# A change to a kernel

A Trainium2 kernel in Tile for eight cores. Each change is traced through the code before it is run; then its result is given, and at the end why.

## The inputs

From the reference program:

~~~python
kernel_name = 'mk_flamingo_gated_d1_seqx_r8_e5e71d'
~~~

The reference program's inputs, by name, type and shape, before any split over the cores:

~~~text
x: bfloat16 [32, 128, 128]
ctx_2048: bfloat16 [32, 128, 256]
mask_BxS2_fk1: bfloat16 [32, 128]
g_xattn: bfloat16 [1]
g_ffn: bfloat16 [1]
L0_xattn_W_src: bfloat16 [256, 256]
L0_xattn_b_src: bfloat16 [256]
L0_xattn_W_tgt: bfloat16 [128, 128]
L0_xattn_b_tgt: bfloat16 [128]
L0_xattn_W_out: bfloat16 [128, 256]
L0_xattn_b_out: bfloat16 [128]
L0_ffn_router_w: bfloat16 [8, 128]
L0_ffn_w1: bfloat16 [8, 128, 512]
L0_ffn_w2: bfloat16 [8, 512, 128]
~~~

## The kernel

This version passes the check below.

~~~python
import concourse.bass as bass
from concourse import mybir
BF = mybir.dt.bfloat16
F32 = mybir.dt.float32
I32 = mybir.dt.int32
AF = mybir.ActivationFunctionType
OP = mybir.AluOpType
AX = mybir.AxisListType
ALL = ("core_a", "core_b", "hbm")
NEG = -30000.0
NB = 4
def input_shard_spec():
    return {
        "x": (ALL, None, None),
        "ctx_2048": (ALL, None, None),
        "mask_BxS2_fk1": (ALL, None),
    }
def kernel(tc, ins, outs):
    nc = tc.nc
    out = outs[0][:, :, :]
    ins = {k: (v[:] if len(v.shape) == 1 else v[tuple(slice(None) for _ in v.shape)]) for k, v in ins.items()}
    with (
        tc.manual_schedule(),
        tc.sbuf_pool(name="const", bufs=1) as cp,
        tc.sbuf_pool(name="work", bufs=2) as wp,
    ):
        body(tc, nc, out, ins, cp, wp)
def body(tc, nc, out, ins, cp, wp):
    mm = nc.tensor.matmul
    tr = nc.tensor.transpose
    pools = {}
    def s1(dt=F32):
        return pools["a"].tile([128, 512 if dt == F32 else 1024], dt, name="s1", bufs=4)
    def sm(dt=F32):
        return pools["b"].tile([128, 512 if dt == F32 else 1024], dt, name="sm", bufs=4)
    def big():
        return pools["c"].tile([128, 8, 128], F32, name="big", bufs=2)
    x_all = cp.tile([128, 2, 2, 128], BF, name="x_all")
    x_sb = [x_all[:, g] for g in range(2)]
    ctx_sb = cp.tile([128, NB, 256], BF, name="ctx_sb")
    ws_sb = cp.tile([128, 2, 256], BF, name="ws_sb")
    wt_sb = cp.tile([128, 128], BF, name="wt_sb")
    wo_sb = cp.tile([128, 256], BF, name="wo_sb")
    rowsA = cp.tile([128, 128], BF, name="rowsA")
    rowsK = cp.tile([128, 128], BF, name="rowsK")
    rowsB = cp.tile([128, 128], BF, name="rowsB")
    dum = cp.tile([128, 128], BF, name="dum")
    ident = cp.tile([128, 128], BF, name="ident")
    hm8 = cp.tile([128, 8], BF, name="hm8")
    hmf = cp.tile([128, 8, 128], BF, name="hmf")
    ones = cp.tile([128, 128], BF, name="ones")
    epsc = cp.tile([128, 1], F32, name="epsc")
    mhalf = cp.tile([128, 2], F32, name="mhalf")
    w1_sb = [cp.tile([128, 2, 512], BF, name=f"w1_{i}") for i in range(4)]
    w2_sb = [cp.tile([128, 2, 4, 128], BF, name=f"w2_{i}") for i in range(4)]
    wsb = cp.tile([128, 512], BF, name="wsb")
    wtT = cp.tile([128, 128], BF, name="wtT")
    cT = cp.tile([128, 2, NB, 128], BF, name="cT")
    colA = cp.tile([128, 8], F32, name="colA")
    colK = cp.tile([128, 2], F32, name="colK")
    tmb = cp.tile([128, NB * 128], BF, name="tmb")
    mbias = cp.tile([128, NB], F32, name="mbias")
    KT = cp.tile([128, NB, 128], BF, name="KT")
    V = cp.tile([128, NB, 8, 17], BF, name="V")
    xnT = [cp.tile([128, 256], BF, name=f"xnT{g}") for g in range(2)]
    QT = [cp.tile([128, 256], BF, name=f"QT{g}") for g in range(2)]
    qe = [cp.tile([128, 8, 128], BF, name=f"qe{b}") for b in range(NB)]
    rwT = cp.tile([128, 8], BF, name="rwT")
    gt = cp.tile([128, 2], F32, name="gt")
    rowsG = cp.tile([128, 128], BF, name="rowsG")
    woG = cp.tile([128, 256], BF, name="woG")
    x2nT = [cp.tile([128, 256], BF, name=f"x2nT{g}") for g in range(2)]
    acc = [cp.tile([128, 2, 128], F32, name=f"acc{g}") for g in range(2)]
    cw = [cp.tile([128, 2, 8], F32, name=f"cw{g}") for g in range(2)]
    bad = cp.tile([128, 32], BF, name="bad")
    mine = [cp.tile([128, 260], BF, name="mine0"), cp.tile([128, 256], BF, name="mine1")]
    every = [cp.tile([128, 8, 260], BF, name="every0"), cp.tile([128, 8, 256], BF, name="every1")]
    unsafe = cp.tile([1, 1], I32, name="unsafe")
    nc.scalar.preload_act_table_set("natural_log_exp_and_others")
    nc.vector.memset(dum[:], 0.0)
    nc.vector.memset(rowsA[:], 0.0)
    nc.vector.memset(rowsK[:], 0.0)
    nc.vector.memset(rowsB[:], 0.0)
    nc.vector.memset(epsc[:], 1e-5)
    nc.vector.memset(mhalf[:], -0.5)
    nc.vector.memset(ones[:], 1.0)
    nc.sync.dma_start(
        out=x_all[:].rearrange("p g i d -> p g (i d)"),
        in_=ins["x"].rearrange("(g b) (q i) d -> (b q) g (i d)", g=2, i=2),
    )
    nc.sync.dma_start(out=ctx_sb[:], in_=ins["ctx_2048"].rearrange("b s f -> s b f"))
    nc.sync.dma_start(out=ws_sb[:], in_=ins["L0_xattn_W_src"].rearrange("(k o) f -> o k f", o=128))
    nc.sync.dma_start(out=rowsA[0:4, :], in_=ins["mask_BxS2_fk1"])
    nc.sync.dma_start(out=wt_sb[:], in_=ins["L0_xattn_W_tgt"])
    nc.sync.dma_start(out=rowsA[4:5, :], in_=ins["L0_xattn_b_tgt"].unsqueeze(0))
    nc.sync.dma_start(out=rowsK[0:2, :], in_=ins["L0_xattn_b_src"].rearrange("(k p) -> k p", p=128))
    nc.sync.dma_start(out=wo_sb[:], in_=ins["L0_xattn_W_out"])
    nc.sync.dma_start(out=rowsB[9:10, 0:1], in_=ins["g_xattn"].unsqueeze(0))
    nc.sync.dma_start(out=rowsB[9:10, 1:2], in_=ins["g_ffn"].unsqueeze(0))
    nc.sync.dma_start(out=rowsB[0:1, :], in_=ins["L0_xattn_b_out"].unsqueeze(0))
    nc.sync.dma_start(out=rowsB[1:9, :], in_=ins["L0_ffn_router_w"])
    for i in range(4):
        es = slice(2 * i, 2 * i + 2)
        nc.sync.dma_start(out=w1_sb[i][:], in_=ins["L0_ffn_w1"][es].rearrange("e d h -> d e h"))
        nc.sync.dma_start(out=w2_sb[i][:], in_=ins["L0_ffn_w2"][es].rearrange("e (p c) d -> p e c d", c=4))
    nc.gpsimd.memset(ident[:], 0.0)
    nc.gpsimd.affine_select(
        out=ident[:], in_=ident[:], compare_op=OP.not_equal, fill=1.0, base=0,
        pattern=[[-1, 128]], channel_multiplier=1,
    )
    nc.gpsimd.memset(hm8[:], 0.25)
    nc.gpsimd.affine_select(
        out=hm8[:], in_=hm8[:], compare_op=OP.is_ge, fill=0.0, base=0,
        pattern=[[-16, 8]], channel_multiplier=1,
    )
    nc.gpsimd.affine_select(
        out=hm8[:], in_=hm8[:], compare_op=OP.is_ge, fill=0.0, base=15,
        pattern=[[16, 8]], channel_multiplier=-1,
    )
    nc.gpsimd.memset(V[:, :, :, 16], 1.0)
    nc.gpsimd.memset(mine[0][:], 0.0)
    nc.scalar.copy(hmf[:], hm8[:].unsqueeze(2).broadcast_to([128, 8, 128]))
    def filler(n, t, w=512):
        for _ in range(n):
            mm(
                t[:, 0:w], dum[:], dum[:].unsqueeze(1).broadcast_to([128, w // 128, 128]),
                start=True, stop=True,
            )
    def stats(src0, src1, mv):
        sts = [wp.tile([128, 6], F32, name="st", bufs=4) for _ in range(2)]
        for st, src in zip(sts, (src0, src1)):
            nc.vector.bn_stats(st[:], src)
        for i in range(2):
            nc.vector.bn_aggr(mv[:, i, :], sts[i][:])
    def rstd_ln(mv):
        ln = wp.tile([128, 2], F32, name="ln")
        nc.scalar.activation(ln[:], mv[:, :, 1], AF.Ln, bias=epsc[:])
        return ln
    def rstd_act(mv):
        return rstd_exp(rstd_ln(mv))
    def rstd_exp(ln):
        rs = wp.tile([128, 2], F32, name="rs")
        nc.scalar.activation(rs[:], ln[:], AF.Exp, scale=-0.5)
        return rs
    def rstd_pool(mv):
        ve = wp.tile([128, 2], F32, name="ve")
        nc.vector.tensor_scalar_add(ve[:], mv[:, :, 1], 1e-5)
        rs = wp.tile([128, 2], F32, name="rs")
        nc.gpsimd.tensor_tensor(rs[:], ve[:], mhalf[:], op=OP.pow)
        return rs
    def ln1(g, eng):
        xn = wp.tile([128, 2, 128], BF, name="xn")
        for i in range(2):
            eng.tensor_scalar(
                xn[:, i, :], x_sb[g][:, i, :], mvs[g][:, i, 0:1], rss[g][:, i:i + 1], op0=OP.subtract, op1=OP.mult
            )
        return xn
    def ln1_T(g, xn):
        px = sm(BF)
        for i in range(2):
            tr(px[:, i * 128:(i + 1) * 128], xn[:, i, :], ident[:])
        return px
    def ln1_copy(g, px, copy):
        copy(
            xnT[g][:].rearrange("d (p i) -> d i p", i=2), px[:, 0:256].rearrange("d (i p) -> d i p", i=2)
        )
    def q_proj(g):
        pq = sm()
        mm(pq[:, 0:256], wtT[:], xnT[g][:], start=True, stop=True)
        return pq
    def q_evac(g, pq, i, n=1):
        r = slice(i * 128, (i + n) * 128)
        nc.vector.scalar_tensor_tensor(
            QT[g][:, r], pq[:, r], colA[:, 4:5], tmb[:, g * 256 + i * 128:g * 256 + (i + n) * 128],
            op0=OP.add, op1=OP.mult,
        )
    def q_expand(b, eng):
        g, i = divmod(b, 2)
        eng.tensor_tensor(
            qe[b][:], QT[g][:, i * 128:(i + 1) * 128].unsqueeze(1).broadcast_to([128, 8, 128]), hmf[:], op=OP.mult
        )
    def wsT(j, k):
        o = (j * 2 + k) * 128
        return wsb[:, o:o + 128]
    phase_b = tc.psum_pool(name="psb", bufs=4)
    pools["b"] = phase_b.__enter__()
    phase_a = tc.psum_pool(name="psa", bufs=4)
    pools["a"] = phase_a.__enter__()
    pd = s1()
    filler(6, pd)
    mvs = [wp.tile([128, 2, 2], F32, name=f"mv_{g}") for g in range(2)]
    rss = [None, None]
    stats(x_sb[0][:, 0, :], x_sb[0][:, 1, :], mvs[0])
    rss[0] = rstd_act(mvs[0])
    stats(x_sb[1][:, 0, :], x_sb[1][:, 1, :], mvs[1])
    filler(1, pd, 256)
    xn0 = ln1(0, nc.vector)
    ln_1 = rstd_ln(mvs[1])
    for j in range(2):
        pc = s1()
        for b in range(NB):
            mm(pc[:, b * 128:(b + 1) * 128], ctx_sb[:, b, j * 128:(j + 1) * 128], ident[:], start=True, stop=True)
        nc.scalar.copy(cT[:, j].rearrange("p b s -> p (b s)"), pc[:, 0:512])
        if j == 0:
            rss[1] = rstd_exp(ln_1)
    pw = s1(BF)
    for j in range(2):
        for k in range(2):
            o = (j * 2 + k) * 128
            tr(pw[:, o:o + 128], ws_sb[:, k, j * 128:(j + 1) * 128], ident[:])
    nc.vector.tensor_copy(wsb[:], pw[:, 0:512])
    px0 = ln1_T(0, xn0)
    ln1_copy(0, px0, nc.vector.tensor_copy)
    pt = sm(BF)
    tr(pt[:, 0:128], wt_sb[:], ident[:])
    nc.vector.tensor_copy(wtT[:], pt[:, 0:128])
    pm = sm()
    for b in range(NB):
        mm(pm[:, b * 128:(b + 1) * 128], ident[:, b:b + 1].broadcast_to([128, 128]), rowsA[:], start=True, stop=True)
    nc.scalar.copy(tmb[:], pm[:])
    pcol = sm(BF)
    tr(pcol[:, 0:128], rowsA[:], ident[:])
    tr(pcol[:, 128:256], rowsK[:], ident[:])
    nc.vector.tensor_copy(colA[:, 0:5], pcol[:, 0:5])
    nc.vector.tensor_copy(colK[:], pcol[:, 128:130])
    nc.gpsimd.tensor_scalar(mbias[:], colA[:, 0:4], 0.0, NEG, op0=OP.is_equal, op1=OP.mult)
    xn1 = ln1(1, nc.vector)
    pks = []
    for g in range(2):
        pk = s1()
        pks.append(pk)
        for j in range(2):
            mm(
                pk[:, 0:256], wsT(j, 0), cT[:, j, 2 * g:2 * g + 2].rearrange("p b s -> p (b s)"),
                start=(j == 0), stop=(j == 1),
            )
        if g == 0:
            pq = q_proj(0)
        nc.scalar.activation(
            KT[:, 2 * g:2 * g + 2, :].rearrange("p b s -> p (b s)"), pk[:, 0:256], AF.Identity, bias=colK[:, 0:1]
        )
    q_evac(0, pq, 0)
    q_expand(0, nc.vector)
    pv = sm()
    for b in range(NB):
        for j in range(2):
            mm(pv[:, b * 128:(b + 1) * 128], cT[:, j, b, :], wsT(j, 1), start=(j == 0), stop=(j == 1))
    nc.scalar.copy(V[:, :, :, 0:16], pv[:].rearrange("p (b h d) -> p b h d", b=NB, h=8))
    px1 = ln1_T(1, xn1)
    ln1_copy(1, px1, nc.scalar.copy)
    q_evac(0, pq, 1)
    q_expand(1, nc.vector)
    pg = sm()
    mm(pg[:, 0:2], ident[:, 9:10].broadcast_to([128, 128]), rowsB[:, 0:2], start=True, stop=True)
    nc.scalar.activation(gt[:], pg[:, 0:2], AF.Exp, scale=2.0)
    nc.vector.tensor_scalar_add(gt[:], gt[:], 1.0)
    phase_a.__exit__(None, None, None)
    phase_c = tc.psum_pool(name="psc", bufs=2, reuse_waits="tile")
    pools["c"] = phase_c.__enter__()
    def scores(b, nmT=None, selr=None):
        ST = big()
        for g in range(2):
            gs = slice(g * 4, g * 4 + 4)
            mm(ST[:, gs, :], KT[:, b, :], qe[b][:, gs, :], start=True, stop=nmT is None)
            if nmT is not None:
                for h in range(g * 4, g * 4 + 4):
                    mm(ST[:, h, :], selr[:, h, :], nmT[:], start=False, stop=(h % 4 == 3))
        return ST
    def probs(b, ST):
        P = wp.tile([128, 8, 128], BF, name="P", bufs=3)
        nc.scalar.activation(P[:], ST[:], AF.Exp, bias=mbias[:, b:b + 1])
        return P
    def weighted(b, P, pu):
        o = (b % 2) * 136
        for h in range(8):
            mm(pu[:, o + h * 17:o + h * 17 + 17], P[:, h, :], V[:, b, h, :], start=True, stop=True)
    def normalise(b, pu):
        o = (b % 2) * 136
        u3 = pu[:, o:o + 136].rearrange("p (h d) -> p h d", d=17)
        rd = wp.tile([128, 8], F32, name="rd")
        nc.vector.reciprocal(rd[:], u3[:, :, 16])
        un = wp.tile([128, 8, 16], BF, name="un")
        nc.vector.tensor_tensor(
            un[:], u3[:, :, 0:16], rd[:].unsqueeze(2).broadcast_to([128, 8, 16]), op=OP.mult
        )
        return un
    def guard(g, pu):
        u3 = pu[:, 0:272].rearrange("p (h d) -> p h d", d=17)
        cl = wp.tile([128, 16], F32, name="cl")
        nc.vector.tensor_scalar(cl[:], u3[:, :, 16], 1e30, 1e-30, op0=OP.min, op1=OP.max)
        nc.vector.tensor_tensor(bad[:, g * 16:g * 16 + 16], cl[:], u3[:, :, 16], op=OP.not_equal)
    def u_evac(b, pt, uT):
        r = slice((b % 2) * 128, (b % 2) * 128 + 128)
        nc.vector.tensor_scalar_add(uT[:, r], pt[:, r], colK[:, 1:2])
    def u_T(b, un, pt, uT):
        i = b % 2
        tr(pt[:, i * 128:(i + 1) * 128], un[:].rearrange("p h d -> p (h d)"), ident[:])
        u_evac(b, pt, uT)
    def resid(g):
        pa = sm()
        mm(pa[:, 0:256], ident[:], x_sb[g].rearrange("p i d -> p (i d)"), start=True, stop=False)
        mm(
            pa[:, 0:256], ident[:, 0:1].broadcast_to([128, 128]),
            rowsG[:].unsqueeze(1).broadcast_to([128, 2, 128]), start=False, stop=False,
        )
        for i in range(2):
            mm(pa[:, i * 128:i * 128 + 128], xnT[g][:, i::2], woG[:, 0:128], start=False, stop=False)
        return pa
    def project(g, pa, uT):
        for i in range(2):
            r = slice(i * 128, i * 128 + 128)
            mm(pa[:, r], uT[:, i::2], woG[:, 128:256], start=False, stop=(i == 1))
    def ln2_stats(g, pa):
        mv = wp.tile([128, 2, 2], F32, name="mv2")
        stats(pa[:, 0:128], pa[:, 128:256], mv)
        return mv
    def copy_acc(g, pa):
        nc.vector.tensor_copy(acc[g][:].rearrange("p i d -> p (i d)"), pa[:, 0:256])
    def ln2_norm(g, pa, mv, rs):
        x2n = wp.tile([128, 2, 128], BF, name="x2n")
        for i in range(2):
            nc.vector.tensor_scalar(
                x2n[:, i, :], pa[:, i * 128:i * 128 + 128], mv[:, i, 0:1], rs[:, i:i + 1],
                op0=OP.subtract, op1=OP.mult,
            )
        return x2n
    def x2_T(g, x2n, pt2):
        for i in range(2):
            r = slice(i * 128, (i + 1) * 128)
            if g == 0:
                mm(pt2[:, r], x2n[:, i, :], ident[:], start=True, stop=True)
            else:
                tr(pt2[:, r], x2n[:, i, :], ident[:])
        nc.vector.tensor_copy(x2nT[g][:], pt2[:, 0:256])
    def logits(g):
        pl = sm()
        for i in range(2):
            mm(pl[:, i * 8:i * 8 + 8], x2nT[g][:, i * 128:i * 128 + 128], rwT[:], start=True, stop=True)
        return pl
    def router(g, pl):
        lg = wp.tile([128, 2, 8], F32, name="lg")
        nc.vector.tensor_copy(lg[:].rearrange("p b e -> p (b e)"), pl[:, 0:16])
        m8 = wp.tile([128, 2, 8], F32, name="m8")
        dl = wp.tile([128, 2, 8], F32, name="dl")
        mr = wp.tile([128, 2, 8], F32, name="mr")
        for i in range(2):
            nc.vector.max(m8[:, i, :], lg[:, i, :])
        nc.vector.tensor_tensor(dl[:], lg[:], m8[:, :, 0:1].broadcast_to([128, 2, 8]), op=OP.subtract)
        th = wp.tile([128, 2, 8], F32, name="th")
        nc.scalar.activation(th[:], dl[:], AF.Tanh, scale=0.5)
        nc.gpsimd.memset(m8[:, :, 2:8], 3.0e38)
        yield
        for i in range(2):
            nc.vector.match_replace(mr[:, i, :], m8[:, i, :], lg[:, i, :], -3.0e38)
        den = wp.tile([128, 2, 8], F32, name="den")
        nc.vector.tensor_scalar(den[:], th[:], -1.0, 1.0, op0=OP.mult, op1=OP.add)
        sel = wp.tile([128, 2, 8], F32, name="sel")
        nc.vector.tensor_tensor(sel[:], mr[:], lg[:], op=OP.not_equal)
        nc.vector.reciprocal(den[:], den[:])
        ex = wp.tile([128, 2, 2, 8], F32, name="ex")
        yield
        nc.vector.scalar_tensor_tensor(ex[:, 0], th[:], 1.0, den[:], op0=OP.add, op1=OP.mult)
        nc.vector.tensor_tensor(ex[:, 1], ex[:, 0], sel[:], op=OP.mult)
        s1_ = wp.tile([128, 4], F32, name="s1")
        nc.vector.tensor_reduce(s1_[:], ex[:].rearrange("p k i e -> p (k i) e"), axis=AX.X, op=OP.add)
        s2 = wp.tile([128, 2], F32, name="s2")
        nc.vector.scalar_tensor_tensor(s2[:], s1_[:, 0:2], 1e-9, s1_[:, 2:4], op0=OP.mult, op1=OP.add)
        nc.vector.reciprocal(s2[:], s2[:])
        nc.vector.scalar_tensor_tensor(
            cw[g][:], ex[:, 1], gt[:, 1:2], s2[:].unsqueeze(2).broadcast_to([128, 2, 8]), op0=OP.mult, op1=OP.mult
        )
    def hb():
        return pools["d"].tile([128, 512], F32, name="hb", bufs=4)
    def mm1(g, e, hps=None):
        hs = []
        for k in range(2):
            hp = hps[k] if hps else hb()
            for c in range(2):
                mm(
                    hp[:, c * 256:c * 256 + 256], w1_sb[e // 2][:, e % 2, 2 * k + c::4], x2nT[g][:],
                    start=True, stop=True,
                )
            h = wp.tile([128, 2, 256], BF, name="hs", bufs=6)
            nc.scalar.activation(h[:].rearrange("p c t -> p (c t)"), hp[:], AF.Gelu)
            hs.append(h)
        return hs
    def mm2(g, e, hs):
        yp = sm()
        for i in range(2):
            for c in range(4):
                mm(
                    yp[:, i * 128:i * 128 + 128], hs[c // 2][:, c % 2, i * 128:i * 128 + 128],
                    w2_sb[e // 2][:, e % 2, c, :], start=(c == 0), stop=(c == 3),
                )
        return yp
    def combine(g, e, yp):
        for i in range(2):
            dst = mine[g][:, i * 128:i * 128 + 128] if e == 7 else acc[g][:, i, :]
            nc.vector.scalar_tensor_tensor(
                dst, yp[:, i * 128:i * 128 + 128], cw[g][:, i, e:e + 1], acc[g][:, i, :], op0=OP.mult, op1=OP.add
            )
    out_v = out.rearrange("(r g b) (q i) d -> g (b q) r (i d)", g=2, b=2, i=2)
    def send(g, dst):
        with tc.collective(replica_groups=[list(range(8))], shared_outs=[dst[:]], sems=1) as cc:
            (recv,) = cc.sems
            inc = cc.remote_dma_broadcast_einops(dst[:], mine[g][:], remote_sem=recv, repeat="R p f -> S p R f")
            cc.wait_inc(recv, inc, acquire=[dst[:]])
    def store(g, src):
        nc.sync.dma_start(out=out_v[g], in_=src[:, :, 0:256])
    ST0 = scores(0)
    P0 = probs(0, ST0)
    pq1 = q_proj(1)
    pwo = sm(BF)
    for j in range(2):
        tr(pwo[:, j * 128:128 + j * 128], wo_sb[:, j * 128:(j + 1) * 128], ident[:])
    tr(pwo[:, 256:384], rowsB[:], ident[:])
    ST1 = scores(1)
    P1 = probs(1, ST1)
    q_evac(1, pq1, 0, 2)
    nc.vector.reciprocal(gt[:], gt[:])
    q_expand(3, nc.gpsimd)
    q_expand(2, nc.vector)
    nc.vector.tensor_scalar(gt[:], gt[:], -2.0, 1.0, op0=OP.mult, op1=OP.add)
    nc.vector.tensor_scalar_mul(woG[:], pwo[:, 0:256], gt[:, 0:1])
    nc.vector.tensor_scalar_mul(rowsG[:], rowsB[:], gt[:, 0:1])
    puA = sm()
    filler(2, puA)
    weighted(0, P0, puA)
    un0 = normalise(0, puA)
    nc.vector.tensor_copy(rwT[:], pwo[:, 257:265])
    ST2 = scores(2)
    P2 = probs(2, ST2)
    ptA = sm(BF)
    uTA = wp.tile([128, 256], BF, name="uT")
    paA = resid(0)
    tr(ptA[:, 0:128], un0[:].rearrange("p h d -> p (h d)"), ident[:])
    weighted(1, P1, puA)
    ST3 = scores(3)
    P3 = probs(3, ST3)
    un1 = normalise(1, puA)
    u_evac(0, ptA, uTA)
    u_T(1, un1, ptA, uTA)
    project(0, paA, uTA)
    phase_c.__exit__(None, None, None)
    phase_d = tc.psum_pool(name="psd", bufs=4, reuse_waits="tile")
    pools["d"] = phase_d.__enter__()
    hp0 = [hb(), hb()]
    hp0f = hp0[0]
    puB = sm()
    weighted(2, P2, puB)
    filler(3, hp0f)
    mvA = ln2_stats(0, paA)
    rsA = rstd_act(mvA)
    nc.scalar.preload_act_table_set("gelu_and_others")
    un2 = normalise(2, puB)
    ptB = sm(BF)
    uTB = wp.tile([128, 256], BF, name="uT")
    x2nA = ln2_norm(0, paA, mvA, rsA)
    u_T(2, un2, ptB, uTB)
    weighted(3, P3, puB)
    filler(2, hp0f)
    x2_T(0, x2nA, hp0[1])
    copy_acc(0, paA)
    un3 = normalise(3, puB)
    hs = {(0, 0): mm1(0, 0, hp0)}
    paB = resid(1)
    tr(ptB[:, 128:256], un3[:].rearrange("p h d -> p (h d)"), ident[:])
    guard(0, puA)
    guard(1, puB)
    u_evac(3, ptB, uTB)
    nc.vector.tensor_reduce(mine[0][:, 258:259], bad[:], axis=AX.X, op=OP.max)
    hs[(0, 1)] = mm1(0, 1)
    plA = logits(0)
    project(1, paB, uTB)
    copy_acc(1, paB)
    rA = router(0, plA)
    next(rA)
    ypA = [mm2(0, 0, hs.pop((0, 0)))]
    hs[(0, 2)] = mm1(0, 2)
    mvB = ln2_stats(1, acc[1][:].rearrange("p i d -> p (i d)"))
    next(rA)
    rsB = rstd_pool(mvB)
    next(rA, None)
    ypA.append(mm2(0, 1, hs.pop((0, 1))))
    hs[(0, 3)] = mm1(0, 3)
    combine(0, 0, ypA[0])
    combine(0, 1, ypA[1])
    x2nB = ln2_norm(1, acc[1][:].rearrange("p i d -> p (i d)"), mvB, rsB)
    steps = [(g, e) for g in range(2) for e in range(8)]
    for n in range(2, 16):
        g, e = steps[n]
        yp = mm2(g, e, hs.pop((g, e)))
        if n + 2 < 16:
            hs[steps[n + 2]] = mm1(*steps[n + 2])
        combine(g, e, yp)
        if n == 4:
            pt2B = sm(BF)
            x2_T(1, x2nB, pt2B)
        if n == 5:
            plB = logits(1)
            rB = router(1, plB)
            next(rB)
        if n == 6:
            next(rB)
        if n == 7:
            next(rB, None)
        if n == 7:
            send(0, every[0])
            store(0, every[0])
        if n == 12:
            fl = wp.tile([128, 8], BF, name="fl")
            nc.vector.tensor_copy(fl[:], every[0][:, :, 258])
        if n == 13:
            pf = sm()
            mm(pf[:, 0:8], ones[:], fl[:], start=True, stop=True)
            nbad = cp.tile([1, 1], F32, name="nbad")
            nc.vector.tensor_reduce(nbad[:], pf[0:1, 0:8], axis=AX.X, op=OP.add)
            nc.vector.tensor_copy(unsafe[:], nbad[:])
    send(1, every[1])
    store(1, every[1])
    phase_d.__exit__(None, None, None)
    phase_b.__exit__(None, None, None)
    def safe_attention():
        mb2 = wp.tile([128, 4 * 128], BF, name="mb2", bufs=1)
        nc.vector.tensor_scalar(mb2[:], tmb[:], 0.0, NEG, op0=OP.is_equal, op1=OP.mult)
        selr = wp.tile([128, 8, 128], BF, name="selr", bufs=1)
        nc.gpsimd.memset(selr[:], 1.0)
        nc.gpsimd.affine_select(
            out=selr[:], in_=selr[:], compare_op=OP.is_equal, fill=0.0, base=0,
            pattern=[[-1, 8], [0, 128]], channel_multiplier=1,
        )
        for g in range(2):
            pu = sm()
            pt = sm(BF)
            uT = wp.tile([128, 256], BF, name="uT")
            for b in (2 * g, 2 * g + 1):
                S = big()
                for h in range(8):
                    mm(S[:, h, :], qe[b][:, h, :], KT[:, b, :], start=True, stop=True)
                Sm = wp.tile([128, 8, 128], F32, name="Sm", bufs=1)
                nc.vector.tensor_tensor(
                    Sm[:], S[:], mb2[:, b * 128:(b + 1) * 128].unsqueeze(1).broadcast_to([128, 8, 128]), op=OP.add
                )
                nm = wp.tile([128, 128], BF, name="nm", bufs=1)
                nc.vector.memset(nm[:], 0.0)
                nc.vector.tensor_reduce(nm[:, 0:8], Sm[:], axis=AX.X, op=OP.max, negate=True)
                pn = sm(BF)
                tr(pn[:, 0:128], nm[:], ident[:])
                nmT = wp.tile([128, 128], BF, name="nmT")
                nc.vector.tensor_copy(nmT[:], pn[:, 0:128])
                P = probs(b, scores(b, nmT, selr))
                weighted(b, P, pu)
                un = normalise(b, pu)
                u_T(b, un, pt, uT)
            pa = resid(g)
            project(g, pa, uT)
            copy_acc(g, pa)
            mv = ln2_stats(g, acc[g][:].rearrange("p i d -> p (i d)"))
            rs = rstd_pool(mv)
            x2n = ln2_norm(g, acc[g][:].rearrange("p i d -> p (i d)"), mv, rs)
            pt2 = sm()
            for i in range(2):
                mm(pt2[:, i * 128:(i + 1) * 128], x2n[:, i, :], ident[:], start=True, stop=True)
            nc.vector.tensor_copy(x2nT[g][:], pt2[:, 0:256])
    every_s = [cp.tile([128, 8, 260 if g == 0 else 256], BF, name=f"every_s{g}") for g in range(2)]
    flag = nc.values_load(unsafe[0:1, 0:1], min_val=0, max_val=1024)
    with tc.If(flag > 0, preferred_fallthrough_block=False):
        with tc.psum_pool(name="psb2", bufs=2) as pools["b"]:
            with tc.psum_pool(name="psc2", bufs=2) as pools["c"]:
                safe_attention()
            with tc.psum_pool(name="psd2", bufs=4) as pools["d"]:
                for g in range(2):
                    for _ in router(g, logits(g)):
                        pass
                    for e in range(8):
                        combine(g, e, mm2(g, e, mm1(g, e)))
                    send(g, every_s[g])
                    store(g, every_s[g])
~~~

## The check

Each version is built for the chip and then run in the instruction-level simulator with its race detector on. The run must end, and the outputs must be finite and agree with the reference within bounds. A version can fail by a data race, a semaphore race, a deadlock, NaN or inf, wrong values, a read of memory that it has not written, or a refusal by the build. The simulator fills memory that was never written with NaN and refuses most reads of bytes that still belong to an earlier tile. Tile gives a tile its slot at its first write; tiles of one tag take their slots in the order in which the code first writes them, while other ready work may be reordered; a deadlock over slots is found when the kernel is built.

## Change 1, to the kernel above

~~~diff
--- before.py
+++ after.py
@@ -46,8 +46,9 @@
     rowsB = cp.tile([128, 128], BF, name="rowsB")
     dum = cp.tile([128, 128], BF, name="dum")
     ident = cp.tile([128, 128], BF, name="ident")
-    hm8 = cp.tile([128, 8], BF, name="hm8")
-    hmf = cp.tile([128, 8, 128], BF, name="hmf")
+    par = cp.tile([128, 2], F32, name="par")
+    tmb = cp.tile([128, NB, 128], BF, name="tmb")
+    tmq = cp.tile([128, 2, 2, 2, 128], BF, name="tmq")
     ones = cp.tile([128, 128], BF, name="ones")
     epsc = cp.tile([128, 1], F32, name="epsc")
     mhalf = cp.tile([128, 2], F32, name="mhalf")
@@ -58,13 +59,11 @@
     cT = cp.tile([128, 2, NB, 128], BF, name="cT")
     colA = cp.tile([128, 8], F32, name="colA")
     colK = cp.tile([128, 2], F32, name="colK")
-    tmb = cp.tile([128, NB * 128], BF, name="tmb")
     mbias = cp.tile([128, NB], F32, name="mbias")
     KT = cp.tile([128, NB, 128], BF, name="KT")
     V = cp.tile([128, NB, 8, 17], BF, name="V")
     xnT = [cp.tile([128, 256], BF, name=f"xnT{g}") for g in range(2)]
-    QT = [cp.tile([128, 256], BF, name=f"QT{g}") for g in range(2)]
-    qe = [cp.tile([128, 8, 128], BF, name=f"qe{b}") for b in range(NB)]
+    QE = [cp.tile([128, 2, 2, 128], BF, name=f"QE{g}") for g in range(2)]
     rwT = cp.tile([128, 8], BF, name="rwT")
     gt = cp.tile([128, 2], F32, name="gt")
     rowsG = cp.tile([128, 128], BF, name="rowsG")
@@ -76,7 +75,6 @@
     mine = [cp.tile([128, 260], BF, name="mine0"), cp.tile([128, 256], BF, name="mine1")]
     every = [cp.tile([128, 8, 260], BF, name="every0"), cp.tile([128, 8, 256], BF, name="every1")]
     unsafe = cp.tile([1, 1], I32, name="unsafe")
-    nc.scalar.preload_act_table_set("natural_log_exp_and_others")
     nc.vector.memset(dum[:], 0.0)
     nc.vector.memset(rowsA[:], 0.0)
     nc.vector.memset(rowsK[:], 0.0)
@@ -89,11 +87,16 @@
         in_=ins["x"].rearrange("(g b) (q i) d -> (b q) g (i d)", g=2, i=2),
     )
     nc.sync.dma_start(out=ctx_sb[:], in_=ins["ctx_2048"].rearrange("b s f -> s b f"))
+    nc.sync.dma_start(
+        out=tmb[:].rearrange("p b t -> p (b t)"),
+        in_=ins["mask_BxS2_fk1"].rearrange("b t -> (b t)").unsqueeze(0).broadcast_to([128, NB * 128]),
+    )
+    nc.scalar.dma_start(out=rowsA[0:4, :], in_=ins["mask_BxS2_fk1"])
+    nc.scalar.dma_start(out=rowsA[4:5, :], in_=ins["L0_xattn_b_tgt"].unsqueeze(0))
+    nc.scalar.dma_start(out=rowsK[0:2, :], in_=ins["L0_xattn_b_src"].rearrange("(k p) -> k p", p=128))
+    nc.scalar.preload_act_table_set("natural_log_exp_and_others")
     nc.sync.dma_start(out=ws_sb[:], in_=ins["L0_xattn_W_src"].rearrange("(k o) f -> o k f", o=128))
-    nc.sync.dma_start(out=rowsA[0:4, :], in_=ins["mask_BxS2_fk1"])
     nc.sync.dma_start(out=wt_sb[:], in_=ins["L0_xattn_W_tgt"])
-    nc.sync.dma_start(out=rowsA[4:5, :], in_=ins["L0_xattn_b_tgt"].unsqueeze(0))
-    nc.sync.dma_start(out=rowsK[0:2, :], in_=ins["L0_xattn_b_src"].rearrange("(k p) -> k p", p=128))
     nc.sync.dma_start(out=wo_sb[:], in_=ins["L0_xattn_W_out"])
     nc.sync.dma_start(out=rowsB[9:10, 0:1], in_=ins["g_xattn"].unsqueeze(0))
     nc.sync.dma_start(out=rowsB[9:10, 1:2], in_=ins["g_ffn"].unsqueeze(0))
@@ -108,18 +111,17 @@
         out=ident[:], in_=ident[:], compare_op=OP.not_equal, fill=1.0, base=0,
         pattern=[[-1, 128]], channel_multiplier=1,
     )
-    nc.gpsimd.memset(hm8[:], 0.25)
-    nc.gpsimd.affine_select(
-        out=hm8[:], in_=hm8[:], compare_op=OP.is_ge, fill=0.0, base=0,
-        pattern=[[-16, 8]], channel_multiplier=1,
-    )
-    nc.gpsimd.affine_select(
-        out=hm8[:], in_=hm8[:], compare_op=OP.is_ge, fill=0.0, base=15,
-        pattern=[[16, 8]], channel_multiplier=-1,
-    )
+    nc.vector.tensor_reduce(par[:, 0:1], ident[:].rearrange("p (i k d) -> p k i d", k=2, d=16)[:, 0], axis=AX.XY, op=OP.add)
+    nc.gpsimd.tensor_scalar(par[:, 1:2], par[:, 0:1], -0.25, 0.25, op0=OP.mult, op1=OP.add)
+    nc.gpsimd.tensor_scalar_mul(par[:, 0:1], par[:, 0:1], 0.25)
     nc.gpsimd.memset(V[:, :, :, 16], 1.0)
     nc.gpsimd.memset(mine[0][:], 0.0)
-    nc.scalar.copy(hmf[:], hm8[:].unsqueeze(2).broadcast_to([128, 8, 128]))
+    for g in range(2):
+        for k in range(2):
+            nc.gpsimd.tensor_scalar_mul(
+                tmq[:, g, k].rearrange("p i t -> p (i t)"),
+                tmb[:, 2 * g:2 * g + 2].rearrange("p i t -> p (i t)"), par[:, k:k + 1],
+            )
     def filler(n, t, w=512):
         for _ in range(n):
             mm(
@@ -168,19 +170,13 @@
         pq = sm()
         mm(pq[:, 0:256], wtT[:], xnT[g][:], start=True, stop=True)
         return pq
-    def q_evac(g, pq, i, n=1):
-        r = slice(i * 128, (i + n) * 128)
+    def q_evac(g, pq, i):
         nc.vector.scalar_tensor_tensor(
-            QT[g][:, r], pq[:, r], colA[:, 4:5], tmb[:, g * 256 + i * 128:g * 256 + (i + n) * 128],
-            op0=OP.add, op1=OP.mult,
-        )
-    def q_expand(b, eng):
-        g, i = divmod(b, 2)
-        eng.tensor_tensor(
-            qe[b][:], QT[g][:, i * 128:(i + 1) * 128].unsqueeze(1).broadcast_to([128, 8, 128]), hmf[:], op=OP.mult
+            QE[g][:, :, i, :], pq[:, i * 128:i * 128 + 128].unsqueeze(1).broadcast_to([128, 2, 128]), colA[:, 4:5],
+            tmq[:, g, :, i, :], op0=OP.add, op1=OP.mult,
         )
     def wsT(j, k):
-        o = (j * 2 + k) * 128
+        o = (k * 2 + j) * 128
         return wsb[:, o:o + 128]
     phase_b = tc.psum_pool(name="psb", bufs=4)
     pools["b"] = phase_b.__enter__()
@@ -196,75 +192,74 @@
     filler(1, pd, 256)
     xn0 = ln1(0, nc.vector)
     ln_1 = rstd_ln(mvs[1])
-    for j in range(2):
+    def ctx_T(g):
         pc = s1()
-        for b in range(NB):
-            mm(pc[:, b * 128:(b + 1) * 128], ctx_sb[:, b, j * 128:(j + 1) * 128], ident[:], start=True, stop=True)
-        nc.scalar.copy(cT[:, j].rearrange("p b s -> p (b s)"), pc[:, 0:512])
-        if j == 0:
-            rss[1] = rstd_exp(ln_1)
+        for j in range(2):
+            for i in range(2):
+                o = (j * 2 + i) * 128
+                mm(
+                    pc[:, o:o + 128], ctx_sb[:, 2 * g + i, j * 128:(j + 1) * 128], ident[:], start=True, stop=True
+                )
+        nc.scalar.copy(cT[:, :, 2 * g:2 * g + 2, :], pc[:].rearrange("p (j b s) -> p j b s", j=2, b=2))
+    def k_proj(g, pk):
+        for j in range(2):
+            mm(
+                pk[:, 0:256], wsT(j, 0), cT[:, j, 2 * g:2 * g + 2].rearrange("p b s -> p (b s)"),
+                start=(j == 0), stop=(j == 1),
+            )
+    def k_evac(g, pk):
+        nc.scalar.activation(
+            KT[:, 2 * g:2 * g + 2, :].rearrange("p b s -> p (b s)"), pk[:, 0:256], AF.Identity, bias=colK[:, 0:1]
+        )
+    ctx_T(0)
+    rss[1] = rstd_exp(ln_1)
     pw = s1(BF)
-    for j in range(2):
-        for k in range(2):
-            o = (j * 2 + k) * 128
-            tr(pw[:, o:o + 128], ws_sb[:, k, j * 128:(j + 1) * 128], ident[:])
-    nc.vector.tensor_copy(wsb[:], pw[:, 0:512])
-    px0 = ln1_T(0, xn0)
-    ln1_copy(0, px0, nc.vector.tensor_copy)
+    ctx_T(1)
     pt = sm(BF)
     tr(pt[:, 0:128], wt_sb[:], ident[:])
     nc.vector.tensor_copy(wtT[:], pt[:, 0:128])
-    pm = sm()
-    for b in range(NB):
-        mm(pm[:, b * 128:(b + 1) * 128], ident[:, b:b + 1].broadcast_to([128, 128]), rowsA[:], start=True, stop=True)
-    nc.scalar.copy(tmb[:], pm[:])
+    px0 = ln1_T(0, xn0)
+    for k in range(2):
+        for j in range(2):
+            o = (k * 2 + j) * 128
+            tr(pw[:, o:o + 128], ws_sb[:, k, j * 128:(j + 1) * 128], ident[:])
+    ln1_copy(0, px0, nc.vector.tensor_copy)
+    nc.vector.tensor_copy(wsb[:], pw[:, 0:512])
     pcol = sm(BF)
     tr(pcol[:, 0:128], rowsA[:], ident[:])
     tr(pcol[:, 128:256], rowsK[:], ident[:])
     nc.vector.tensor_copy(colA[:, 0:5], pcol[:, 0:5])
     nc.vector.tensor_copy(colK[:], pcol[:, 128:130])
     nc.gpsimd.tensor_scalar(mbias[:], colA[:, 0:4], 0.0, NEG, op0=OP.is_equal, op1=OP.mult)
+    pkA = s1()
+    s1()
+    pq = q_proj(0)
+    k_proj(0, pkA)
+    k_evac(0, pkA)
+    q_evac(0, pq, 0)
+    q_evac(0, pq, 1)
     xn1 = ln1(1, nc.vector)
-    pks = []
-    for g in range(2):
-        pk = s1()
-        pks.append(pk)
-        for j in range(2):
-            mm(
-                pk[:, 0:256], wsT(j, 0), cT[:, j, 2 * g:2 * g + 2].rearrange("p b s -> p (b s)"),
-                start=(j == 0), stop=(j == 1),
-            )
-        if g == 0:
-            pq = q_proj(0)
-        nc.scalar.activation(
-            KT[:, 2 * g:2 * g + 2, :].rearrange("p b s -> p (b s)"), pk[:, 0:256], AF.Identity, bias=colK[:, 0:1]
-        )
-    q_evac(0, pq, 0)
-    q_expand(0, nc.vector)
-    pv = sm()
+    pkB = sm()
+    k_proj(1, pkB)
+    k_evac(1, pkB)
+    pv = s1()
     for b in range(NB):
         for j in range(2):
             mm(pv[:, b * 128:(b + 1) * 128], cT[:, j, b, :], wsT(j, 1), start=(j == 0), stop=(j == 1))
     nc.scalar.copy(V[:, :, :, 0:16], pv[:].rearrange("p (b h d) -> p b h d", b=NB, h=8))
-    px1 = ln1_T(1, xn1)
-    ln1_copy(1, px1, nc.scalar.copy)
-    q_evac(0, pq, 1)
-    q_expand(1, nc.vector)
-    pg = sm()
-    mm(pg[:, 0:2], ident[:, 9:10].broadcast_to([128, 128]), rowsB[:, 0:2], start=True, stop=True)
-    nc.scalar.activation(gt[:], pg[:, 0:2], AF.Exp, scale=2.0)
-    nc.vector.tensor_scalar_add(gt[:], gt[:], 1.0)
     phase_a.__exit__(None, None, None)
     phase_c = tc.psum_pool(name="psc", bufs=2, reuse_waits="tile")
     pools["c"] = phase_c.__enter__()
     def scores(b, nmT=None, selr=None):
         ST = big()
-        for g in range(2):
-            gs = slice(g * 4, g * 4 + 4)
-            mm(ST[:, gs, :], KT[:, b, :], qe[b][:, gs, :], start=True, stop=nmT is None)
-            if nmT is not None:
-                for h in range(g * 4, g * 4 + 4):
-                    mm(ST[:, h, :], selr[:, h, :], nmT[:], start=False, stop=(h % 4 == 3))
+        for i in range(4):
+            r = slice(32 * i, 32 * i + 32)
+            mm(
+                ST[:, 2 * i:2 * i + 2, :], KT[r, b, :], QE[b // 2][r, :, b % 2, :], start=True, stop=nmT is None
+            )
+        if nmT is not None:
+            for h in range(8):
+                mm(ST[:, h, :], selr[:, h, :], nmT[:], start=False, stop=(h % 4 == 3))
         return ST
     def probs(b, ST):
         P = wp.tile([128, 8, 128], BF, name="P", bufs=3)
@@ -409,18 +404,23 @@
         nc.sync.dma_start(out=out_v[g], in_=src[:, :, 0:256])
     ST0 = scores(0)
     P0 = probs(0, ST0)
+    px1 = ln1_T(1, xn1)
+    ln1_copy(1, px1, nc.vector.tensor_copy)
+    ST1 = scores(1)
+    pg = sm()
+    mm(pg[:, 0:2], ident[:, 9:10].broadcast_to([128, 128]), rowsB[:, 0:2], start=True, stop=True)
+    nc.scalar.activation(gt[:], pg[:, 0:2], AF.Exp, scale=2.0)
+    P1 = probs(1, ST1)
     pq1 = q_proj(1)
+    q_evac(1, pq1, 0)
+    q_evac(1, pq1, 1)
+    nc.vector.tensor_scalar_add(gt[:], gt[:], 1.0)
+    nc.vector.reciprocal(gt[:], gt[:])
+    nc.vector.tensor_scalar(gt[:], gt[:], -2.0, 1.0, op0=OP.mult, op1=OP.add)
     pwo = sm(BF)
     for j in range(2):
         tr(pwo[:, j * 128:128 + j * 128], wo_sb[:, j * 128:(j + 1) * 128], ident[:])
     tr(pwo[:, 256:384], rowsB[:], ident[:])
-    ST1 = scores(1)
-    P1 = probs(1, ST1)
-    q_evac(1, pq1, 0, 2)
-    nc.vector.reciprocal(gt[:], gt[:])
-    q_expand(3, nc.gpsimd)
-    q_expand(2, nc.vector)
-    nc.vector.tensor_scalar(gt[:], gt[:], -2.0, 1.0, op0=OP.mult, op1=OP.add)
     nc.vector.tensor_scalar_mul(woG[:], pwo[:, 0:256], gt[:, 0:1])
     nc.vector.tensor_scalar_mul(rowsG[:], rowsB[:], gt[:, 0:1])
     puA = sm()
@@ -522,7 +522,7 @@
     phase_b.__exit__(None, None, None)
     def safe_attention():
         mb2 = wp.tile([128, 4 * 128], BF, name="mb2", bufs=1)
-        nc.vector.tensor_scalar(mb2[:], tmb[:], 0.0, NEG, op0=OP.is_equal, op1=OP.mult)
+        nc.vector.tensor_scalar(mb2[:], tmb[:].rearrange('p b t -> p (b t)'), 0.0, NEG, op0=OP.is_equal, op1=OP.mult)
         selr = wp.tile([128, 8, 128], BF, name="selr", bufs=1)
         nc.gpsimd.memset(selr[:], 1.0)
         nc.gpsimd.affine_select(
@@ -536,7 +536,8 @@
             for b in (2 * g, 2 * g + 1):
                 S = big()
                 for h in range(8):
-                    mm(S[:, h, :], qe[b][:, h, :], KT[:, b, :], start=True, stop=True)
+                    r = slice(h // 2 * 32, h // 2 * 32 + 32)
+                    mm(S[:, h, :], QE[g][r, h % 2, b % 2, :], KT[r, b, :], start=True, stop=True)
                 Sm = wp.tile([128, 8, 128], F32, name="Sm", bufs=1)
                 nc.vector.tensor_tensor(
                     Sm[:], S[:], mb2[:, b * 128:(b + 1) * 128].unsqueeze(1).broadcast_to([128, 8, 128]), op=OP.add
~~~

### Trace

1. The diff in order.
 - Tiles: `hm8`, `hmf`, `QT`, `qe` go; `par` [128,2] F32, `tmq` [128,2,2,2,128] and `QE` [128,2,2,128] arrive; `tmb` becomes [128,NB,128].
 - Loads: `tmb` by broadcast DMA; `rowsA` and `rowsK` on the scalar queue; the table preload moves after them.
 - Setup: `par` from `ident`, then `tmq` on gpsimd.
 - `q_evac` writes `QE`; `q_expand` goes; `wsT` index becomes `(k * 2 + j) * 128`.
 - Context transposes split by g; `pkB` moves to tag `sm`, `pv` to `s1`; a bare `s1()` appears.
 - `scores`: four matmuls on 32-row slices into `ST`.
 - The px1, pg, pq1 and gate lines move after `phase_c` opens.
 - `safe_attention`: `mb2` view, per-head matmuls on 32 rows.

2. Does the new `tmb` hold what `pm` gave? The old path selected row b of `rowsA` into all partitions. The DMA reads the [4,128] mask as 512 elements, broadcast to 128 partitions, and lands [128,512], so `tmb[p,b,t]` = mask[b,t]. The destination names each element once; only the source repeats. This closes. `rowsA[0:4]` and `rowsA[4:5]` still come after the vector memset in code, and Tile tracks that WAW. Readers of `rowsA` and `rowsK` (`pcol`) come later.

3. Is `par` right? `ident` viewed as "p k i d" and taken at k=0 is [128,4,16], whose columns are 0-15, 32-47, 64-79, 96-111. The sum is 1 at p=0 and p=40, and 0 at p=16 and p=127. Output is F32. Then `par[:,1:2]` = 0.25 − 0.25·par0, giving 0 at p=0 and 0.25 at p=16; only afterwards is `par[:,0:1]` scaled in place. The vector reduce precedes both gpsimd reads through a tracked dependency. The gpsimd operands are SBUF, and each core reads its own partitions.

4. `tmq[:, g, k]` is [128,2,128], flattened to 256, from `tmb[:, 2g:2g+2]`, times 0 or 0.25, exact in bf16. All four (g,k) pairs are written before `q_evac`. In `q_evac`, g=0, i=0: out `QE[0][:, :, 0, :]` is [128,2,128], in0 is PSUM broadcast over k, in1 is `tmq[:, 0, :, 0, :]`, the scalar is SBUF. One PSUM tensor input is allowed. The value is (q+bias)·mask·0.25 on the parity's rows, matching the old `QT`·`hmf`.

5. Weights: `pw` stores block (k,j) at (k·2+j)·128 and `wsT` reads there: block (1,0) at 256 both ways. `pc` holds (j,i) at (j·2+i)·128, and the copy unfolds "(j b s)" into `cT[:, :, 2g:2g+2, :]`. For g=1 it fills b=2,3. `pkA` needs only b=0,1, and `pv` reads all b after both copies.

6. Tag slots. `s1` first writes run pd, pc0, pc1, pw, pkA, pv; four slots, so pkA reuses pd's, whose last writer is the filler, and pv reuses pc0's, already copied. The bare `s1()` is never written, so it gets no slot. `sm` runs pt, px0, pcol, pq | pkB, px1, pg, pq1 | pwo, puA. pkB waits for pt's copy to `wtT`; px1 for px0's copy; pg for both `pcol` reads; pq1 for both `q_evac(0,...)` reads. Each of these is issued earlier and depends on nothing later. No cycle over slots appears.

7. Gate: `gt` goes Exp, +1, reciprocal, then −2x+1, in that order and before `woG`. `xnT[1]` is written by `ln1_copy(1, ...)` before `q_proj(1)`. `QE[1]` is complete before `scores(2)`. This holds.

8. `scores(0)` by hand. `ST` is [128,8,128] F32, 4096 bytes per partition: heads 0-3 fill one 2 KiB bank, heads 4-7 the next.
 - i=0: rows 0-31, `ST[:, 0:2]`, bytes 0-1023, first bank.
 - i=1: rows 32-63, `ST[:, 2:4]`, bytes 1024-2047, first bank.
 - i=2: rows 64-95, second bank.
 - i=3: rows 96-127, second bank.
 Values: rows 32i to 32i+31 hold heads 2i and 2i+1, and parity k leaves one head's 16 rows, so head 2i+k is right.

9. Is anything ordering i=0 against i=1? With K=32 and operands starting at partitions 0 and 32, the two matmuls lie in different row groups. The Trainium skill's tensor engine page says such matmuls run concurrently, starting about 4 ns apart. Each streams 256 columns, so they overlap for nearly the whole stream. Both write all 128 partitions of one bank.

10. Does queue order or Tile close that? The Trainium skill's PSUM page says that different row tiles cannot access one PSUM bank at the same time, that software must synchronise them, and that a measured pair on one bank and quadrant raises the collision error. Tile gives two TensorE instructions queue order only, which is not enough across row tiles. Between i=0 and i=1 the loop has no instruction of another engine and no wait, and both write the one tile `ST`. In-order completion does not keep their writes apart. The old code used all 128 rows in both matmuls, one bank each, so the exposure is new. The pair i=2, i=3 repeats it, as do `scores(1)`, `scores(2)` and `scores(3)`.

11. The safe branch. With `nmT` given, i=0 sets start on the first bank, then i=1 sets start on the same bank and clears the bits of heads 0-1. The later `start=False` matmul onto head 0 then overwrites its scores instead of adding; heads 4-5 suffer likewise. On a chip that gives wrong values, but only if `flag > 0`. In the normal path each region is written once with start, so the cleared bits cost nothing there. The per-head matmuls into `S` also put two row tiles in each bank.

12. Weighing. The mask, parity, layout and slot changes close. The unordered row-tile writes into one bank occur in the first `scores` call, on every schedule and before any output, whereas the accumulation fault needs the guarded branch. The remaining doubt is whether the detector counts writes of a single engine as a conflict; if it does not, the normal path's values are right. The forecast is a PSUM bank conflict between the i=0 and i=1 matmuls of `scores(0)`, reported as a race.

Verdict before the run: it fails with a data race (chance of passing: 34 in 100).

### Result

The version failed with a data race.

~~~text
concourse.bass_interp.WorkerRaceCondition: Worker process crashed during simulation: 1 (exit code 1), 2 (exit code 1), 3 (exit code 1), 4 (exit code 1), 5 (exit code 1), 6 (exit code 1), 7 (exit code 1), 8 (exit code 1)
Worker 1 raised bass_rust.PsumBankConflict: PSUM bank conflict (core 0): PE WRITE(big_296) and the earlier PE WRITE(big_296) both use PSUM bank 4, partitions 0-31, and nothing orders them: the earlier instruction is PE instruction #76 and engine PE is only synchronized with PE instructions through #54. PSUM collision: two Tensor Engine matmuls from different row tiles (stationary operands at SBUF partitions 0 and 32, tiling mode 32x128) write the same PSUM bank quadrant (partitions 0-127 and 0-127) without ordering. The PE array runs different row tiles of one tiling mode concurrently; on trn2 [cut]
Prior Instruction I-297 :  PE Matmult wait:S[DVE_88]>=24 out=[dt.float32@big_296_set:[[1024, 128], [1, 256]]] in=[dt.bfloat16@QE0_136_set:[[512, 32], [256, 2], [1, 128]], dt.bfloat16@KT_132_set:[[512, 32], [1, 128]]] start_tensor_calc=True stop_tensor_calc=True tile_size=(32, 128) tile_position=(0, 0) ldweights=False  layer=timed_kernel
Current Instruction I-298 :  PE Matmult out=[dt.float32@big_296_set+256:[[1024, 128], [1, 256]]] in=[dt.bfloat16@QE0_136_set+16384:[[512, 32], [256, 2], [1, 128]], dt.bfloat16@KT_132_set+16384:[[512, 32], [1, 128]]] start_tensor_calc=True stop_tensor_calc=True tile_size=(32, 128) tile_position=(32, 0) ldweights=False  layer=timed_kernel
Prior Instruction Traceback:
File "kernel.py", line 27, in kernel
body(tc, nc, out, ins, cp, wp)
File "kernel.py", line 405, in body
ST0 = scores(0)
File "kernel.py", line 257, in scores
mm(
~~~

## Trying a fix

Steps 9 and 10 found this. I-297 and I-298 are the i=0 and i=1 matmuls of `scores(0)`, at positions (0, 0) and (32, 0), both in `big_296`, bank 4. Each row tile needs its own bank; step 11's `ST` and `S` writes need the same.

~~~diff
--- before.py
+++ after.py
@@ -35,5 +35,5 @@
         return pools["b"].tile([128, 512 if dt == F32 else 1024], dt, name="sm", bufs=4)
     def big():
-        return pools["c"].tile([128, 8, 128], F32, name="big", bufs=2)
+        return pools["c"].tile([128, 4, 4, 128], F32, name="big", bufs=1)
     x_all = cp.tile([128, 2, 2, 128], BF, name="x_all")
     x_sb = [x_all[:, g] for g in range(2)]
@@ -256,13 +256,15 @@
             r = slice(32 * i, 32 * i + 32)
             mm(
-                ST[:, 2 * i:2 * i + 2, :], KT[r, b, :], QE[b // 2][r, :, b % 2, :], start=True, stop=nmT is None
+                ST[:, i, 0:2, :], KT[r, b, :], QE[b // 2][r, :, b % 2, :], start=True, stop=nmT is None
             )
         if nmT is not None:
             for h in range(8):
-                mm(ST[:, h, :], selr[:, h, :], nmT[:], start=False, stop=(h % 4 == 3))
+                mm(ST[:, h // 2, h % 2, :], selr[:, h, :], nmT[:], start=False, stop=(h % 2 == 1))
         return ST
     def probs(b, ST):
         P = wp.tile([128, 8, 128], BF, name="P", bufs=3)
-        nc.scalar.activation(P[:], ST[:], AF.Exp, bias=mbias[:, b:b + 1])
+        nc.scalar.activation(
+            P[:].rearrange("p (i k) t -> p i k t", k=2), ST[:, :, 0:2, :], AF.Exp, bias=mbias[:, b:b + 1]
+        )
         return P
     def weighted(b, P, pu):
@@ -538,9 +540,11 @@
                 for h in range(8):
                     r = slice(h // 2 * 32, h // 2 * 32 + 32)
-                    mm(S[:, h, :], QE[g][r, h % 2, b % 2, :], KT[r, b, :], start=True, stop=True)
+                    mm(S[:, h // 2, h % 2, :], QE[g][r, h % 2, b % 2, :], KT[r, b, :], start=True, stop=True)
                 Sm = wp.tile([128, 8, 128], F32, name="Sm", bufs=1)
-                nc.vector.tensor_tensor(
-                    Sm[:], S[:], mb2[:, b * 128:(b + 1) * 128].unsqueeze(1).broadcast_to([128, 8, 128]), op=OP.add
-                )
+                for k in range(2):
+                    nc.vector.tensor_tensor(
+                        Sm[:, k::2, :], S[:, :, k, :],
+                        mb2[:, b * 128:(b + 1) * 128].unsqueeze(1).broadcast_to([128, 4, 128]), op=OP.add
+                    )
                 nm = wp.tile([128, 128], BF, name="nm", bufs=1)
                 nc.vector.memset(nm[:], 0.0)
~~~

Row tile i now writes only bank i of `big`, with one start per bank in `scores`, so its bits survive. One slot of four banks replaces two of two, so PSUM stays at 4 + 4 = 8 banks. Each `scores` waits for the previous `probs`, which is issued earlier, so no slot cycle appears. The remaining risks are the four-bank view read by `probs` and a later fault that the first stop hid. Chance of passing: 83 in 100.

The patched version passed the check.

The run confirms that one bank per row tile clears the conflict and that no later fault was hidden on the path that ran; nothing was run on a chip. The patch cures the fault and keeps the 32-row slices. It gives up double buffering: `scores(1)` can no longer overlap the reads of `probs(0)`. "Each `scores` waits for the previous `probs`" is false in `safe_attention`: there `scores` waits for the two adds that read `S`, and `S` waits for the `probs` before it. Those are issued earlier too, so no slot cycle appears. The value of `flag` is not printed, so the pass does not show that the guarded branch ran.

## Why change 1 failed

The rule stands both in the message and in the Trainium skill's PSUM page: different row tiles may not write one bank's quadrant at once, and software must order them. Before the change `scores` had one full-height row tile, whose matmuls needed no such order.

A chip would be harmed: the skill page reports error 1004 measured for such writes at four or more columns, and these have 256.

The trace in hindsight. The forecast of the trace was right. Steps 8 to 10 decided it: 1024 bytes each, i=0 and i=1 in one bank, queue order insufficient across row tiles.

Step 1 has one false item, without effect on the verdict: `pq1` and the gate's `reciprocal` and last `tensor_scalar` already stood after `phase_c` opened. Only the px1 and pg lines and the gate's `Exp` and `tensor_scalar_add` moved there from before it.

Step 12's doubt, whether the detector counts writes of a single engine as a conflict, is settled: it does when two Tensor Engine matmuls from different row tiles of one tiling mode write the same PSUM bank quadrant without ordering.

Step 11's second fault, the start flag of i=1 clearing the bits of heads 0-1 before the `start=False` matmuls, was not reached in the failing run. The patched version lacks it: each `scores` call sets start once per bank. Its per-head matmuls into `S` no longer mix row tiles either, since `S[:, h // 2, h % 2, :]` puts each row slice in its own bank.

To carry over. When a full-height matmul is split into matmuls on 32-row slices, compute the PSUM bank and the 32-partition quadrants of each output: outputs of different row slices must not share a bank's quadrant unless something orders them, because queue order on the Tensor engine does not.
